# A change to a kernel

A Trainium2 kernel in Tile for eight cores. Each change is traced through the code before it is run; then its result is given, and at the end why.

## The inputs

From the reference program:

~~~python
kernel_name = 'mk_adaln_ffn_d1_seqx_r4_7fd389'
~~~

The reference program's inputs, by name, type and shape, before any split over the cores:

~~~text
x: bfloat16 [16, 256, 512]
cond_2048: bfloat16 [16, 512]
L0_cond_Wq: bfloat16 [256, 256]
L0_cond_Wk: bfloat16 [256, 256]
L0_cond_Wv: bfloat16 [256, 256]
L0_cond_b: bfloat16 [1]
L0_ffn_w_gate_up: bfloat16 [4096, 512]
L0_ffn_w_proj: bfloat16 [512, 2048]
~~~

## The kernel

This version passes the check below.

~~~python
import concourse.tile as tile
import concourse.bass as bass
from concourse import mybir
from concourse.masks import make_identity
BF = mybir.dt.bfloat16
F32 = mybir.dt.float32
I32 = mybir.dt.int32
U16 = mybir.dt.uint16
AF = mybir.ActivationFunctionType
ALU = mybir.AluOpType
AX = mybir.AxisListType
GROUP = [list(range(8))]
EPS = 1.1920928955078125e-07
SAFE = 300.0
def input_shard_spec():
    c = ("core_a", "core_b", "hbm")
    return {
        "x": (c, None, None),
        "cond_2048": (c, None),
        "L0_ffn_w_gate_up": (c, None),
        "L0_ffn_w_proj": (None, c),
    }
def kernel(tc, ins, outs):
    nc = tc.nc
    out = outs[0]
    x, cond = ins["x"], ins["cond_2048"]
    with tc.sbuf_pool(name="cs", bufs=1) as cs, \
         tc.sbuf_pool(name="wk", bufs=2) as wk, \
         tc.psum_pool(name="ps3", bufs=1) as ps3, \
         tc.psum_pool(name="ps1", bufs=2) as ps1, \
         tc.psum_pool(name="psV", bufs=1) as psV, \
         tc.psum_pool(name="psG", bufs=2) as psG, \
         tc.manual_schedule():
        wqkv = cs.tile([128, 3, 2, 256], BF, name="wqkv")
        xt = cs.tile([128, 4, 512], BF, name="xt")
        wg = cs.tile([128, 3072], BF, name="wg")
        mr = cs.tile([2, 512], BF, name="mr")
        xr = x[:, :, :].rearrange("b (k p) t -> p b k t", p=128)
        wsrc = ins["L0_ffn_w_gate_up"][:, :].rearrange("(a p) d -> p a d", p=128)
        wdst = wg[:, 0:2048].rearrange("p (a d) -> p a d", a=4)
        nc.scalar.dma_start(out=wqkv[:, 1, 0], in_=ins["L0_cond_Wk"][0:128, :])
        nc.scalar.dma_start(out=mr[:], in_=cond[:, :])
        nc.sync.dma_start(out=wqkv[:, 0, 0], in_=ins["L0_cond_Wq"][0:128, :])
        nc.sync.dma_start(out=xt[:, 0:2], in_=xr[:, 0])
        nc.sync.dma_start(out=wdst[:, 0:2], in_=wsrc[:, 0:2])
        for i, n in enumerate(("L0_cond_Wq", "L0_cond_Wk")):
            nc.sync.dma_start(out=wqkv[:, i, 1], in_=ins[n][128:256, :])
        nc.sync.dma_start(out=wqkv[:, 2], in_=ins["L0_cond_Wv"][:, :].rearrange("(a p) c -> p a c", p=128))
        nc.sync.dma_start(out=wdst[:, 2:4], in_=wsrc[:, 2:4])
        nc.sync.dma_start(out=xt[:, 2:4], in_=xr[:, 1])
        nc.sync.dma_start(out=wg[:, 2048:3072].rearrange("p (a d) -> p a d", a=4),
                          in_=ins["L0_ffn_w_proj"][:, :].rearrange("(a p) d -> p a d", p=128))
        warm = cs.tile([128, 512], BF, name="warm")
        nc.vector.memset(warm[:], 0.0)
        one = cs.tile([128, 1], F32, name="one")
        nc.vector.memset(one[:], 1.0)
        ones_bf = cs.tile([128, 1], BF, name="ones_bf")
        nc.vector.memset(ones_bf[:], 1.0)
        mhalf = cs.tile([128, 1], F32, name="mhalf")
        nc.vector.memset(mhalf[:], -0.5)
        tdum = cs.tile([128, 1], F32, name="tdum")
        nc.scalar.activation(tdum[:], one[:], AF.Exp)
        ident = cs.tile([128, 128], BF, name="ident")
        make_identity(nc, ident[:])
        pidx = cs.tile([128, 1], I32, name="pidx")
        nc.gpsimd.iota(pidx[:], pattern=[[0, 1]], base=0, channel_multiplier=1)
        jidx = cs.tile([128, 128], I32, name="jidx")
        nc.gpsimd.iota(jidx[:], pattern=[[1, 128]], base=0, channel_multiplier=0)
        ph = cs.tile([128, 1], I32, name="ph")
        nc.vector.tensor_scalar(ph[:], pidx[:], 4, None, op0=ALU.arith_shift_right)
        par = cs.tile([128, 1], I32, name="par")
        nc.vector.tensor_scalar(par[:], ph[:], 1, None, op0=ALU.bitwise_and)
        jh = cs.tile([128, 128], I32, name="jh")
        nc.vector.tensor_scalar(jh[:], jidx[:], 4, None, op0=ALU.arith_shift_right)
        phf = cs.tile([128, 1], F32, name="phf")
        nc.vector.tensor_copy(phf[:], ph[:])
        eo = cs.tile([128, 2], F32, name="eo")
        nc.vector.tensor_scalar(eo[:, 0:1], par[:], 0, None, op0=ALU.is_equal)
        nc.vector.tensor_scalar(eo[:, 1:2], par[:], 1, None, op0=ALU.is_equal)
        bdiag = cs.tile([128, 128], F32, name="bdiag")
        nc.vector.tensor_scalar(bdiag[:], jh[:], phf[:, 0:1], None, op0=ALU.is_equal)
        b64 = cs.tile([128, 128], BF, name="b64")
        nc.vector.memset(b64[:], 0.0)
        nc.vector.memset(b64[0:64, 0:64], 1.0)
        nc.vector.memset(b64[64:128, 64:128], 1.0)
        ones2 = cs.tile([2, 128], BF, name="ones2")
        nc.vector.memset(ones2[:], 1.0)
        wps = ps3.tile([128, 3, 512], F32, name="wps", tag="t3")
        for _ in range(7):
            nc.tensor.matmul(wps[:, 0], warm[:, 0:128], warm[:], start=True, stop=True)
        def warm_pe(n, pool, tag):
            d = pool.tile([128, 512], F32, name="warmps", tag=tag)
            for _ in range(n):
                nc.tensor.matmul(d[:], warm[:, 0:128], warm[:], start=True, stop=True)
        wT = cs.tile([128, 3, 2, 256], BF, name="wT")
        def wtrans(parts, pool, tag, copy):
            tp = pool.tile([128, len(parts), 2, 128], BF, name="tp", tag=tag)
            for n, (i, ob) in enumerate(parts):
                for cb in range(2):
                    nc.tensor.transpose(tp[:, n, cb], wqkv[:, i, ob, cb * 128:(cb + 1) * 128], ident[:])
            (i, ob), (j, ob2) = parts[0], parts[-1]
            if i == j:
                dst = wT[:, i].rearrange("p c (o f) -> p o c f", o=2)[:, ob:ob2 + 1]
            else:
                dst = wT[:, i:j + 1, :, ob * 128:(ob + 1) * 128]
            if copy is nc.scalar:
                nc.scalar.copy(dst, tp[:])
            else:
                copy.tensor_copy(dst, tp[:])
        mcol = cs.tile([128, 10], F32, name="mcol")
        eff = cs.tile([2, 512], BF, name="eff")
        gd = cs.tile([2, 2], BF, name="gd")
        def mask_a():
            a0 = cs.tile([2, 512], F32, name="a0")
            am = cs.tile([2, 1], F32, name="am")
            gv = cs.tile([2, 1], F32, name="gv")
            nc.vector.tensor_scalar(a0[:], mr[:], -1.0, 1.0, op0=ALU.mult, op1=ALU.add)
            nc.vector.tensor_reduce(out=am[:], in_=a0[:], op=ALU.min, axis=AX.X)
            nc.vector.tensor_scalar(eff[:], a0[:], am[:, 0:1], None, op0=ALU.is_equal)
            nc.vector.tensor_scalar(gv[:], am[:], 0.0, None, op0=ALU.is_equal)
            nc.vector.tensor_scalar(gd[:], ident[0:2, 0:2], gv[:, 0:1], None, op0=ALU.mult)
        def mask_b():
            mps = psV.tile([128, 10], F32, name="mps", tag="v")
            for kb in range(4):
                nc.tensor.matmul(mps[:, 2 * kb:2 * kb + 2], eff[:, kb * 128:(kb + 1) * 128], ident[0:2, 0:2],
                                 start=True, stop=True)
            nc.tensor.matmul(mps[:, 8:10], ones2[:], gd[:], start=True, stop=True)
            nc.scalar.copy(mcol[:], mps[:])
        qs, ks, vs, yT = {}, {}, {}, {}
        BV = dict(pool=psV, tag="v")
        BG = dict(pool=psG, tag="g")
        qst = {}
        def qk_mm(c, i, pool=psG, tag="g"):
            b, ob = divmod(c, 2)
            osl = slice(ob * 128, ob * 128 + 128)
            qp = pool.tile([128, 512], F32, name="qk"[i] + "p", tag=tag)
            for cb in range(2):
                nc.tensor.matmul(qp[:], wT[:, i, cb, osl], xt[:, 2 * b + cb], start=cb == 0, stop=cb == 1)
            return qp
        def gate(c, qm, km, dst, mid=None):
            qk = wk.tile([128, 1], F32, name="qk")
            nc.vector.tensor_mul(qk[:], qm[:], km)
            if mid:
                mid()
            bp = psV.tile([128, 1], F32, name="bp", tag="v")
            nc.tensor.matmul(bp[:], bdiag[:], qk[:], start=True, stop=True)
            nc.vector.scalar_tensor_tensor(dst[:], bp[:].broadcast_to([128, 2]), SAFE, eo[:],
                                           op0=ALU.is_le, op1=ALU.mult)
        def rmax(out, in_):
            nc.vector.tensor_reduce(out=out, in_=in_, op=ALU.max, axis=AX.X, apply_absolute_value=True)
        def gq(c):
            return mcol[:, 8 + c // 2:9 + c // 2]
        def q_part(c, bank):
            qp = qk_mm(c, 0, **bank)
            qs[c] = cs.tile([128, 512], BF, name=f"qt{c}")
            nc.vector.tensor_copy(qs[c][:], qp[:])
        kps = {}
        def k_mm(c, bank):
            kps[c] = qk_mm(c, 1, **bank)
        def k_evac(c):
            kp = kps[c]
            kr = wk.tile([128, 512], BF, name="kr")
            nc.vector.tensor_scalar(kr[:], kp[:], gq(c), None, op0=ALU.mult)
            qst.setdefault(c, {})["kr"] = kr
        def k_part(c, bank):
            k_mm(c, bank)
            k_evac(c)
        def q_max(c):
            qm = wk.tile([128, 1], F32, name="qm")
            rmax(qm[:], qs[c][:])
            qst.setdefault(c, {})["qm"] = qm
        def k_max(c):
            km = wk.tile([128, 1], F32, name="km")
            rmax(km[:], qst[c]["kr"][:])
            qst[c]["km"] = km
        def qkv_b(c, mid=None):
            kr, qm, km = (qst[c][n] for n in ("kr", "qm", "km"))
            g = wk.tile([128, 2], F32, name="g")
            gate(c, qm, km[:], g, mid)
            ke = cs.tile([128, 2, 512], BF, name=f"ke{c}")
            for p in range(2):
                nc.vector.tensor_scalar(ke[:, p], kr[:], g[:, p:p + 1], None, op0=ALU.mult)
            ks[c] = ke
        def qkv_first():
            qp = qk_mm(0, 0)
            kp = qk_mm(0, 1)
            mask_b()
            qt = cs.tile([128, 512], BF, name="qt0")
            kr = wk.tile([128, 512], BF, name="kr")
            qm = wk.tile([128, 1], F32, name="qm")
            km = wk.tile([128, 1], F32, name="km")
            rmax(qm[:], qp[:])
            rmax(km[:], kp[:])
            nc.scalar.copy(qt[:], qp[:])
            nc.scalar.activation(kr[:], kp[:], AF.Copy, scale=gq(0))
            qs[0], qst[0] = qt, dict(kr=kr, qm=qm, km=km)
        def vproj(b, h, pool=psG, tag="g"):
            if h == 0:
                va = cs.tile([128, 4, 16, 17], BF, name=f"va{b}")
                vs[b] = va
                nc.gpsimd.tensor_copy(va[:, :, :, 16],
                                      mcol[:, b:8:2].unsqueeze(2).broadcast_to([128, 4, 16]))
            va = vs[b]
            vp = pool.tile([128, 2, 16, 16], F32, name="vp", tag=tag)
            for j in range(2):
                tb = 2 * h + j
                for cb in range(2):
                    nc.tensor.matmul(vp[:, j].rearrange("p a d -> p (a d)"),
                                     xt[:, 2 * b + cb, tb * 128:(tb + 1) * 128], wT[:, 2, cb],
                                     start=cb == 0, stop=cb == 1)
            nc.vector.tensor_tensor(va[:, 2 * h:2 * h + 2, :, 0:16], vp[:],
                                    mcol[:, 4 * h + b:4 * h + b + 3:2].unsqueeze(2).unsqueeze(3)
                                    .broadcast_to([128, 2, 16, 16]), op=ALU.mult)
        sc, pt = {}, {}
        def scores(k):
            c, pr, kb = k // 8, (k % 8) // 4, k % 4
            t3 = ps3.tile([128, 3, 512], F32, name="t3")
            t1 = ps1.tile([128, 512], F32, name="t1")
            for i in range(4):
                r = 32 * i
                nc.tensor.matmul(t3[:, i] if i < 3 else t1[:], ks[c][r:r + 32, pr, kb * 128:(kb + 1) * 128],
                                 qs[c][r:r + 32], start=True, stop=True)
            sc[k] = (t3, t1)
        def exp_a(k):
            p = wk.tile([128, 4, 512], BF, name="p", bufs=9)
            nc.scalar.activation(p[:, 0:3], sc[k][0][:], AF.Exp, scale=0.25)
            pt[k] = p
        def exp_b(k):
            nc.scalar.activation(pt[k][:, 3], sc[k][1][:], AF.Exp, scale=0.25)
        pvt = {}
        def pv_head(c, pr, i):
            b, ob = divmod(c, 2)
            if i == 0:
                pvt[c, pr] = psV.tile([128, 4, 4, 17], F32, name="pv", tag="v")
            pv = pvt[c, pr]
            k0 = 8 * c + 4 * pr
            for qb in range(4):
                for kb in range(4):
                    nc.tensor.matmul(pv[:, qb, i], pt[k0 + kb][:, i, qb * 128:(qb + 1) * 128],
                                     vs[b][:, kb, 8 * ob + 2 * i + pr], start=kb == 0, stop=kb == 3)
            if i == 3:
                if pr == 0:
                    yT[c] = cs.tile([128, 4, 2, 64], BF, name=f"y{c}")
                y = yT[c]
                rc = wk.tile([128, 4, 4], F32, name="rc")
                nc.vector.reciprocal(rc[:], pv[:, :, :, 16])
                nc.vector.tensor_tensor(y[:, :, pr].rearrange("p q (h d) -> p q h d", d=16),
                                        pv[:, :, :, 0:16], rc[:].unsqueeze(3).broadcast_to([128, 4, 4, 16]),
                                        op=ALU.mult)
        WA = [cs.tile([128, 8, 1024], BF, name=f"WA{i}") for i in range(3)]
        wst = {}
        def w_load(i, evac, pool=psG, tag="g"):
            tp = pool.tile([128, 1024], BF, name="tpw", tag=tag)
            for j in range(8):
                if i < 2:
                    src = wg[:, (2 * i + j % 2) * 512 + (j // 2) * 128:][:, 0:128]
                else:
                    src = wg[:, 2048 + (j % 4) * 256 + (j // 4) * 128:][:, 0:128]
                nc.tensor.transpose(tp[:, j * 128:(j + 1) * 128], src, ident[:])
            raw = wk.tile([128, 1024], BF, name="wraw")
            ab = wk.tile([128, 1024], BF, name="wabs")
            wst[i] = [raw, ab]
            if evac == "act":
                nc.scalar.copy(raw[:], tp[:])
            else:
                nc.vector.tensor_copy(raw[:], tp[:])
                w_abs(i)
        def w_abs(i):
            raw, ab = wst[i]
            nc.vector.tensor_scalar(ab[:].bitcast(U16), raw[:].bitcast(U16), 0x7FFF, None, op0=ALU.bitwise_and)
        def w_scale(i, j, pool=psG, tag="g"):
            raw, ab = wst[i][0:2]
            if j == 0:
                wst[i].append(wk.tile([128, 1024], BF, name="whalf"))
            half = wst[i][2]
            sp = pool.tile([128, 512], F32, name="sp", tag=tag)
            nc.tensor.matmul(sp[:], b64[:], ab[:, j * 512:(j + 1) * 512], start=True, stop=True)
            nc.vector.tensor_scalar(half[:, j * 512:(j + 1) * 512], sp[:], 1.0 / 128.0, 0.5e-8,
                                    op0=ALU.mult, op1=ALU.max)
        def w_gt(i):
            raw, ab, half = wst[i]
            nc.vector.tensor_tensor(ab[:], ab[:], half[:], op=ALU.is_gt)
        def w_sign(i):
            raw, ab, half = wst[i]
            nc.vector.tensor_scalar(raw[:].bitcast(U16), raw[:].bitcast(U16), 0x8000, None, op0=ALU.bitwise_and)
            nc.vector.tensor_tensor(raw[:].bitcast(U16), raw[:].bitcast(U16), half[:].bitcast(U16),
                                    op=ALU.bitwise_or)
        def w_send(i, eng):
            raw, ab, half = wst[i]
            mine = cs.tile([128, 1024], BF, name=f"mine{i}")
            eng.tensor_tensor(mine[:], raw[:], ab[:], op=ALU.mult)
            with tc.collective(replica_groups=GROUP, shared_outs=[WA[i][:]], sems=1) as cc:
                inc = cc.remote_dma_broadcast_einops(WA[i][:], mine[:], remote_sem=cc.sems[0],
                                                     repeat="R p f -> S p R f")
                cc.wait_inc(cc.sems[0], inc, acquire=[WA[i][:]])
        hT, h2T, gut = {}, {}, {}
        HBS = ((0, 1, 4, 5), (8, 9, 12, 13), (2, 3, 6, 7), (10, 11, 14, 15))
        def gu_mm(hc, u, tail=False):
            c, pr = divmod(hc, 2)
            if pr == 0 and u == 0:
                hT[c] = wk.tile([128, 16, 128], BF, name="h")
                h2T[c] = wk.tile([128, 16, 128], BF, name="h2")
            if tail and u % 2:
                gt = ps1.tile([128, 512], F32, name="gu1", tag="t1")
            else:
                gt = psG.tile([128, 512], F32, name="gu", tag="g")
            gu = gt[:].rearrange("p (a f) -> p a f", a=8)
            ysl = yT[c][:, :, pr]
            for i in range(8):
                hb = HBS[u][i % 4]
                r = hb // 4 + (4 if i >= 4 else 0)
                wv = WA[(hb % 4) // 2][:, r].rearrange("p (k f) -> p k f", k=4)
                for kb in range(4):
                    nc.tensor.matmul(gu[:, i], wv[:, kb, (hb % 2) * 128:(hb % 2) * 128 + 128], ysl[:, kb],
                                     start=kb == 0, stop=kb == 3)
            gut[hc, u] = gu
        def gu_act(hc, u, last=False):
            c, pr = divmod(hc, 2)
            gu = gut[hc, u]
            th = wk.tile([128, 4, 64], BF, name="tanh", bufs=3)
            nc.scalar.activation(th[:], gu[:, 0:4], AF.Tanh)
            sl = wk.tile([128, 4, 64], BF, name="sl", bufs=3)
            nc.vector.scalar_tensor_tensor(sl[:], th[:], 1.0, gu[:, 0:4], op0=ALU.add, op1=ALU.mult)
            hd = hT[c][:, 4 * u:4 * u + 4].rearrange("p j (i e d) -> p j i e d", e=2, d=16)[:, :, :, pr]
            h2d = h2T[c][:, 4 * u:4 * u + 4].rearrange("p j (i e d) -> p j i e d", e=2, d=16)[:, :, :, pr]
            nc.vector.tensor_tensor(hd, sl[:].rearrange("p j (i d) -> p j i d", d=16),
                                    gu[:, 4:8].rearrange("p j (i d) -> p j i d", d=16), op=ALU.mult)
            (nc.vector if last else nc.gpsimd).tensor_tensor(h2d, hd, hd, op=ALU.mult)
        ppt, invt, sst = {}, {}, {}
        def sumsq(c, lo=0, hi=16, tail=False):
            if lo == 0:
                sst[c] = (ps1 if tail else psV).tile([128, 1], F32, name="ss", tag="t1" if tail else "v")
            ss = sst[c]
            for hb in range(lo, hi):
                nc.tensor.matmul(ss[:], h2T[c][:, hb], ones_bf[:], start=hb == 0, stop=hb == 15)
            if hi == 16:
                v = wk.tile([128, 1], F32, name="v")
                nc.vector.tensor_scalar(v[:], ss[:], 0.25 / 2048.0, EPS / 16.0, op0=ALU.mult, op1=ALU.add)
                inv = wk.tile([128, 1], F32, name="inv")
                nc.gpsimd.tensor_tensor(inv[:], v[:], mhalf[:], op=ALU.pow)
                invt[c] = inv
        def proj(c, lo, hi, d0, d1, pool=None, tag="v"):
            if lo == 0 and (c, d0) not in ppt:
                ppt[c, d0] = (pool or psV).tile([128, d1 - d0], F32, name="pp", tag=tag)[:]
            for j in range(lo, hi):
                hb = HBS[j // 4][j % 4]
                o = (hb % 2) * 512
                nc.tensor.matmul(ppt[c, d0], hT[c][:, j], WA[2][:, hb // 2, o + d0:o + d1],
                                 start=j == 0, stop=j == 15)
        ot = {}
        def scale_res(c, d0, d1):
            if c not in ot:
                ot[c] = cs.tile([128, 512], BF, name=f"o{c}")
            nc.vector.scalar_tensor_tensor(ot[c][:, d0:d1], ppt[c, d0], invt[c][:, 0:1], xt[:, c, d0:d1],
                                           op0=ALU.mult, op1=ALU.add)
        def projq(c, q):
            proj(c, 0, 16, q * 128, q * 128 + 128)
            scale_res(c, q * 128, q * 128 + 128)
        def send(c, d0=0, d1=512):
            b, ob = divmod(c, 2)
            every = cs.tile([128, 8, d1 - d0], BF, name=f"every{c}_{d0}")
            with tc.collective(replica_groups=GROUP, shared_outs=[every[:]], sems=1) as cc:
                inc = cc.remote_dma_broadcast_einops(every[:], ot[c][:, d0:d1], remote_sem=cc.sems[0],
                                                     repeat="R p f -> S p R f")
                cc.wait_inc(cc.sems[0], inc, acquire=[every[:]])
            dst = out[:, ob * 128:(ob + 1) * 128, d0:d1].rearrange("(r b) p t -> b p r t", b=2)
            nc.sync.dma_start(out=dst[b], in_=every[:])
        mask_a()
        wtrans([(0, 0)], psG, "g", nc.scalar)
        wtrans([(1, 0)], psG, "g", nc.scalar)
        for _ in range(2):
            nc.tensor.matmul(wps[:, 1], warm[:, 0:128], warm[:], start=True, stop=True)
        qkv_first()
        w_load(0, "act")
        qkv_b(0, lambda: wtrans([(0, 1), (1, 1)], ps1, "t1", nc.vector))
        wtrans([(2, 0), (2, 1)], ps1, "t1", nc.scalar)
        scores(0)
        w_abs(0)
        w_scale(0, 0)
        w_scale(0, 1)
        fill = {k: [] for k in range(64)}
        post = {k: [] for k in range(64)}
        def at(k, fn, *a, **kw):
            fill[k].append((fn, a, kw))
        at(1, warm_pe, 2, **BV)
        at(2, warm_pe, 2, **BV)
        at(4, warm_pe, 2, **BG)
        at(0, w_gt, 0)
        at(0, w_sign, 0)
        at(0, w_send, 0, nc.vector)
        at(0, vproj, 0, 0)
        at(0, vproj, 0, 1)
        at(1, w_load, 1, "dve")
        at(2, w_scale, 1, 0)
        at(2, w_scale, 1, 1)
        at(2, w_gt, 1)
        at(2, w_sign, 1)
        at(2, w_send, 1, nc.vector)
        at(3, q_part, 1, BG)
        at(3, k_mm, 1, BG)
        at(4, k_evac, 1)
        at(4, q_max, 1)
        at(4, k_max, 1)
        at(6, w_load, 2, "dve", **BV)
        at(7, w_scale, 2, 0, **BV)
        at(9, w_scale, 2, 1, **BV)
        at(9, w_gt, 2)
        at(10, k_part, 2, BV)
        at(10, w_sign, 2)
        at(10, w_send, 2, nc.vector)
        at(11, vproj, 1, 0, **BV)
        at(11, q_max, 2)
        at(12, k_max, 2)
        at(13, vproj, 1, 1, **BV)
        at(15, q_part, 3, BV)
        at(16, q_max, 3)
        at(19, k_part, 3, BV)
        at(19, k_max, 3)
        for c in range(2):
            at(8 * c + 14, sumsq, c)
        at(30, sumsq, 2)
        bg = {k: fill[k] for k in fill}
        fill = {k: [] for k in range(64)}
        for hc in range(8):
            c, pr = divmod(hc, 2)
            at(4 * hc + 4, pv_head, c, pr, 2)
            at(4 * hc + 4, pv_head, c, pr, 3)
        for k in range(40):
            fill[k].extend(bg[k])
        late = []
        for hc in range(8):
            for u in range(4):
                k = 4 * hc + 5 + u
                if k < 32:
                    at(k, gu_mm, hc, u)
                    post[k + 1].append((hc, u))
                else:
                    late.append((hc, u))
        for c, k in ((1, 5), (2, 12), (3, 20)):
            at(k, qkv_b, c)
        at(9, q_part, 2, BV)
        for c in range(3):
            for q, k in enumerate((14, 17, 18, 21)):
                if 8 * c + k < 32:
                    at(8 * c + k, projq, c, q)
            if c < 2:
                at(8 * c + 21, send, c)
        for hc in range(8):
            c, pr = divmod(hc, 2)
            at(4 * hc + 3, pv_head, c, pr, 0)
            at(4 * hc + 3, pv_head, c, pr, 1)
        for k in range(32):
            exp_a(k)
            for cu in post[k]:
                gu_act(*cu)
            exp_b(k)
            if k < 31:
                scores(k + 1)
            for fn, a, kw in fill[k]:
                fn(*a, **kw)
        for cu in post[32]:
            gu_act(*cu)
        for fn, a, kw in fill[32]:
            fn(*a, **kw)
        for q in range(1, 4):
            pool, tag = ((psG, "g"), (ps1, "t1"), (psV, "v"))[q - 1]
            proj(2, 0, 16, q * 128, q * 128 + 128, pool, tag)
            scale_res(2, q * 128, q * 128 + 128)
        send(2)
        prev = None
        for j, (hc, u) in enumerate(late):
            gu_mm(hc, u, tail=True)
            if prev:
                gu_act(*prev)
            prev = (hc, u)
        gu_act(*prev, last=True)
        proj(3, 0, 12, 0, 256)
        sumsq(3, 0, 12, tail=True)
        sumsq(3, 12, 16, tail=True)
        proj(3, 12, 16, 0, 256)
        scale_res(3, 0, 256)
        send(3, 0, 256)
        proj(3, 0, 16, 256, 512, pool=psG, tag="g")
        scale_res(3, 256, 512)
        send(3, 256, 512)
~~~

## The check

Each version is built for the chip and then run in the instruction-level simulator with its race detector on. The run must end, and the outputs must be finite and agree with the reference within bounds. A version can fail by a data race, a semaphore race, a deadlock, NaN or inf, wrong values, a read of memory that it has not written, or a refusal by the build. The simulator fills memory that was never written with NaN and refuses most reads of bytes that still belong to an earlier tile. Tile gives a tile its slot at its first write; tiles of one tag take their slots in the order in which the code first writes them, while other ready work may be reordered; a deadlock over slots is found when the kernel is built.

## Change 1, to the kernel above

~~~diff
--- before.py
+++ after.py
@@ -85,6 +85,8 @@
         nc.vector.memset(b64[64:128, 64:128], 1.0)
         ones2 = cs.tile([2, 128], BF, name="ones2")
         nc.vector.memset(ones2[:], 1.0)
+        idf2 = cs.tile([2, 2], F32, name="idf2")
+        nc.vector.tensor_copy(idf2[:], ident[0:2, 0:2])
         wps = ps3.tile([128, 3, 512], F32, name="wps", tag="t3")
         for _ in range(7):
             nc.tensor.matmul(wps[:, 0], warm[:, 0:128], warm[:], start=True, stop=True)
@@ -129,7 +131,7 @@
         qs, ks, vs, yT = {}, {}, {}, {}
         BV = dict(pool=psV, tag="v")
         BG = dict(pool=psG, tag="g")
-        qst = {}
+        qst, gs, unsafe = {}, {}, {}
         def qk_mm(c, i, pool=psG, tag="g"):
             b, ob = divmod(c, 2)
             osl = slice(ob * 128, ob * 128 + 128)
@@ -175,7 +177,8 @@
             qst[c]["km"] = km
         def qkv_b(c, mid=None):
             kr, qm, km = (qst[c][n] for n in ("kr", "qm", "km"))
-            g = wk.tile([128, 2], F32, name="g")
+            g = cs.tile([128, 2], F32, name=f"g{c}")
+            gs[c] = g
             gate(c, qm, km[:], g, mid)
             ke = cs.tile([128, 2, 512], BF, name=f"ke{c}")
             for p in range(2):
@@ -194,6 +197,12 @@
             nc.scalar.copy(qt[:], qp[:])
             nc.scalar.activation(kr[:], kp[:], AF.Copy, scale=gq(0))
             qs[0], qst[0] = qt, dict(kr=kr, qm=qm, km=km)
+        def flag(c):
+            n = psV.tile([1, 1], F32, name="nsafe", tag="v")
+            for j in range(4):
+                nc.tensor.matmul(n[:], gs[c + j // 2][:, j % 2:j % 2 + 1], one[:], start=j == 0, stop=j == 3)
+            unsafe[c] = cs.tile([1, 1], I32, name=f"unsafe{c}")
+            nc.vector.tensor_scalar(unsafe[c][:], n[:], 255.5, None, op0=ALU.is_lt)
         def vproj(b, h, pool=psG, tag="g"):
             if h == 0:
                 va = cs.tile([128, 4, 16, 17], BF, name=f"va{b}")
@@ -247,6 +256,43 @@
                 nc.vector.tensor_tensor(y[:, :, pr].rearrange("p q (h d) -> p q h d", d=16),
                                         pv[:, :, :, 0:16], rc[:].unsqueeze(3).broadcast_to([128, 4, 4, 16]),
                                         op=ALU.mult)
+        def exact_attention(c):
+            b, ob = divmod(c, 2)
+            kp = qk_mm(c, 1, **BV)
+            mx = wk.tile([128, 4, 512], BF, name="mx", tag="p", bufs=9)
+            kx, qh, px, pxt = (mx[:, n] for n in range(4))
+            nc.vector.tensor_scalar(kx, kp[:], gq(c), None, op0=ALU.mult)
+            bias = wk.tile([2, 512], BF, name="bias", bufs=1)
+            nc.vector.tensor_scalar(bias[:], eff[:], -1.0, 1e30, op0=ALU.add, op1=ALU.mult)
+            sel = wk.tile([2, 128], BF, name="sel", bufs=1)
+            nc.vector.tensor_scalar(sel[:], ones2[:], idf2[:, b:b + 1], None, op0=ALU.mult)
+            for h in range(8):
+                i, pr = divmod(h, 2)
+                nc.vector.tensor_scalar(qh, qs[c][:], bdiag[:, 16 * h:16 * h + 1], None, op0=ALU.mult)
+                for qb in range(4):
+                    sp = psV.tile([128, 512], F32, name="sx", tag="v")
+                    nc.tensor.matmul(sp[:], qh[:, qb * 128:(qb + 1) * 128], kx, start=True, stop=False)
+                    nc.tensor.matmul(sp[:], sel[:], bias[:], start=False, stop=True)
+                    nm = wk.tile([128, 1], F32, name="nm", bufs=1)
+                    nc.vector.tensor_reduce(out=nm[:], in_=sp[:], op=ALU.max, axis=AX.X)
+                    nc.vector.tensor_scalar(nm[:], nm[:], -0.25, None, op0=ALU.mult)
+                    nc.scalar.activation(px, sp[:], AF.Exp, bias=nm[:, 0:1], scale=0.25)
+                    tp = psV.tile([128, 4, 128], BF, name="pxt", tag="v")
+                    for kb in range(4):
+                        nc.tensor.transpose(tp[:, kb], px[:, kb * 128:(kb + 1) * 128], ident[:])
+                    nc.vector.tensor_copy(pxt, tp[:].rearrange("p k q -> p (k q)"))
+                    pv = psV.tile([128, 17], F32, name="pvx", tag="v")
+                    for kb in range(4):
+                        nc.tensor.matmul(pv[:], pxt[:, kb * 128:(kb + 1) * 128], vs[b][:, kb, 8 * ob + h], start=kb == 0, stop=kb == 3)
+                    rc = wk.tile([128, 1], F32, name="rcx", bufs=1)
+                    nc.vector.reciprocal(rc[:], pv[:, 16:17])
+                    nc.vector.tensor_scalar(yT[c][:, qb, pr, 16 * i:16 * i + 16], pv[:, 0:16], rc[:, 0:1], None,
+                                            op0=ALU.mult)
+        def exact_ffn(c, parts):
+            for pr in parts:
+                for u in range(4):
+                    gu_mm(2 * c + pr, u, bank=BV)
+                    gu_act(2 * c + pr, u)
         WA = [cs.tile([128, 8, 1024], BF, name=f"WA{i}") for i in range(3)]
         wst = {}
         def w_load(i, evac, pool=psG, tag="g"):
@@ -295,12 +341,14 @@
                 cc.wait_inc(cc.sems[0], inc, acquire=[WA[i][:]])
         hT, h2T, gut = {}, {}, {}
         HBS = ((0, 1, 4, 5), (8, 9, 12, 13), (2, 3, 6, 7), (10, 11, 14, 15))
-        def gu_mm(hc, u, tail=False):
+        def gu_mm(hc, u, tail=False, bank=None):
             c, pr = divmod(hc, 2)
-            if pr == 0 and u == 0:
+            if pr == 0 and u == 0 and c not in hT:
                 hT[c] = wk.tile([128, 16, 128], BF, name="h")
                 h2T[c] = wk.tile([128, 16, 128], BF, name="h2")
-            if tail and u % 2:
+            if bank:
+                gt = bank["pool"].tile([128, 512], F32, name="gux", tag=bank["tag"])
+            elif tail and u % 2:
                 gt = ps1.tile([128, 512], F32, name="gu1", tag="t1")
             else:
                 gt = psG.tile([128, 512], F32, name="gu", tag="g")
@@ -336,9 +384,9 @@
             if hi == 16:
                 v = wk.tile([128, 1], F32, name="v")
                 nc.vector.tensor_scalar(v[:], ss[:], 0.25 / 2048.0, EPS / 16.0, op0=ALU.mult, op1=ALU.add)
-                inv = wk.tile([128, 1], F32, name="inv")
-                nc.gpsimd.tensor_tensor(inv[:], v[:], mhalf[:], op=ALU.pow)
-                invt[c] = inv
+                if c not in invt:
+                    invt[c] = cs.tile([128, 1], F32, name=f"inv{c}")
+                nc.gpsimd.tensor_tensor(invt[c][:], v[:], mhalf[:], op=ALU.pow)
         def proj(c, lo, hi, d0, d1, pool=None, tag="v"):
             if lo == 0 and (c, d0) not in ppt:
                 ppt[c, d0] = (pool or psV).tile([128, d1 - d0], F32, name="pp", tag=tag)[:]
@@ -438,13 +486,37 @@
                     late.append((hc, u))
         for c, k in ((1, 5), (2, 12), (3, 20)):
             at(k, qkv_b, c)
+            if c != 2:
+                at(k + 1, flag, c - 1)
         at(9, q_part, 2, BV)
         for c in range(3):
             for q, k in enumerate((14, 17, 18, 21)):
                 if 8 * c + k < 32:
                     at(8 * c + k, projq, c, q)
-            if c < 2:
-                at(8 * c + 21, send, c)
+        def exact01():
+            with tc.If(nc.values_load(unsafe[0][0:1, 0:1], min_val=0, max_val=1) == 1):
+                for c in range(2):
+                    for d in (hT, h2T):
+                        hx = wk.tile([128, 4, 512], BF, name="hx", tag="p", bufs=9)
+                        d[c] = hx[:].rearrange("p a (b t) -> p (a b) t", b=4)
+                    exact_attention(c)
+                    exact_ffn(c, (0, 1))
+                    sumsq(c)
+                    for q in range(4):
+                        del ppt[c, 128 * q]
+                        projq(c, q)
+            send(0)
+            send(1)
+        def exact23():
+            with tc.If(nc.values_load(unsafe[2][0:1, 0:1], min_val=0, max_val=1) == 1):
+                exact_attention(2)
+                exact_ffn(2, (0, 1))
+                sumsq(2)
+                del ppt[2, 0]
+                projq(2, 0)
+                exact_attention(3)
+                exact_ffn(3, (0,))
+        at(29, exact01)
         for hc in range(8):
             c, pr = divmod(hc, 2)
             at(4 * hc + 3, pv_head, c, pr, 0)
@@ -462,6 +534,7 @@
             gu_act(*cu)
         for fn, a, kw in fill[32]:
             fn(*a, **kw)
+        exact23()
         for q in range(1, 4):
             pool, tag = ((psG, "g"), (ps1, "t1"), (psV, "v"))[q - 1]
             proj(2, 0, 16, q * 128, q * 128 + 128, pool, tag)
~~~

### Trace

1. Hunks in the diff's order.
- `idf2` [2,2] F32 in `cs`, copied from `ident`.
- `gs` and `unsafe` are new dicts.
- `g` moves from `wk` to `cs` as `g{c}`.
- `flag(c)` adds a [1,1] PSUM tile on tag "v", four matmuls and an I32 [1,1] tile.
- `exact_attention` uses psV tag "v", wk tag "p" (9 slots), and new tags `bias`, `sel`, `nm`, `rcx` with one slot each.
- `exact_ffn` calls `gu_mm` with bank BV.
- `gu_mm` gains `bank` and the test `c not in hT`.
- `inv` becomes a `cs` tile per c.
- `flag` is scheduled at 6 and 21. `send(0)` and `send(1)` move into `exact01` at 29. `exact23` follows fill[32].

2. Does `flag` compute the right condition? `eo` holds a 1 in exactly one of two columns per partition, so a safe c gives `g` a total of 128. The loop takes `gs[c + j // 2][:, j % 2:j % 2 + 1]`: j=0,1 give both columns of c, and j=2,3 those of c+1. All safe sums to 256, and one zeroed row gives 255, below 255.5. Start at j=0 and stop at j=3 form one group in one bank. Both operands are F32, as with `bdiag` and `qk`; the output is one partition.

3. Are `gs[0..3]` written before `flag`? `gs[0]` comes from the direct `qkv_b(0, ...)`, `gs[1]` from step 5, `gs[2]` from 12, `gs[3]` from 20. The test `c != 2` leaves `flag(0)` at 6 and `flag(2)` at 21. Each follows its producers.

4. Does `nsafe` cut into a live tile of tag "v", which has one slot? A `pv` tile lives from the end of fill[4hc+3] to the front of fill[4hc+4]. At 6 the list is `w_load(2)` on BV, `gu_mm(0,1)`, `flag(0)`; the `tpw` tile is copied inside `w_load`. At 7 `w_scale` opens and closes its `sp` before `pv_head`, which was appended last. At 21 `flag(2)` precedes `projq(0,3)`, and pv for hc=4 ended at 20. No tile is straddled.

5. What is live on tag "v" at 29? The list is `gu_mm(6,0)` on psG, `projq(1,3)`, then `exact01`; `at(29, exact01)` runs after the projq entries. hc=6 finished its `pv` at 28 and hc=7 starts at 31. `sumsq(2)` and `projq(2,0)` come at 30. The slot is free at the If. The `gut[6,0]` tile and `scores(30)` are live across it, but in psG, ps3 and ps1, which the block never allocates: `exact_ffn` passes `bank=BV`.

6. Inside the block, can the single "v" slot cycle on itself? Trip h=0, qb=0: `sx` is written by two matmuls, read by the reduce and the Exp, and is then dead. `pxt` takes the slot, four transposes, one copy, dead. `pvx` follows, then reciprocal and scale. No tile is needed after its successor's first write. `kp` is consumed by `kx` before the first `sx`. In `exact_ffn` each `gux` is read by its own `gu_act` before the next `gu_mm`. The last trip h=7, qb=3 is the same.

7. Tag "p" with nine slots: the block first-writes `mx`, hT's `hx`, h2T's `hx`, for two c, six tiles in all. Live at 29 are p28 and p29, because hc=6 consumed p24 to p27 by 28. Two plus six is eight at most. Does p31 then collide? A strict ring would hand p31 the slot of p28, which is read until 32. Tile is described as taking slots from a free pool, and the block's six tiles are dead by then: `hT[0]` and `hT[1]` are not read after the If, and the sends read `ot`. A slot is therefore available.

8. Shapes of `hx`: [128,4,512] split with b=4 gives t=128, so [128,16,128], equal to the old `h`. Slicing in `gu_act`, `proj` and `sumsq` works on that view. In `exact01` the entry exists, so `c not in hT` skips the old tag "h". For c=2 in `exact23`, and pr=0 of c=3, the existing h tiles are rewritten.

9. Is the attention arithmetic legal and right? `bdiag[:, 16*h]` selects partitions 16h to 16h+15. `sel` is one on row b, so the second matmul adds 0 or -1e30 by key. Exp takes scale 0.25 and a [128,1] bias `nm` of -0.25·max. V index `8 * ob + h` equals 8ob+2i+pr, and the destination `yT[c][:, qb, pr, 16 * i:16 * i + 16]` matches the layout in `pv_head`. `idf2` is F32, matching its pointer use. The bf16 transposes write contiguous runs of 128, the form the Trainium skill calls exact.

10. Dict keys: `del ppt[c, 128 * q]` needs four entries for c=0 and 1. Their steps are 14, 17, 18, 21 and 22, 25, 26, 29, all done by 29. `ppt[2, 0]` is made at 30, before `exact23`. `hT[3]` exists from 29; late (6,3) then repeats one block.

11. If the branch is not taken, does anything outside read a tile that only the block writes? Sends read `ot[0]` and `ot[1]`, written by `scale_res` earlier. `invt[2]` is written at 30 and `yT[3]` by 32. If it is taken, the same persistent tiles are overwritten, and `invt` in `cs` cannot lose a slot in between.

12. SBUF in bytes. `cs` before: weights, x, mask, constants, wT and mask scratch 24256; qt 4096; ke 8192; va 4352; y 4096; WA 49152; mine 6144; o 4096; every 32768. That is 137152. Added: idf2 32, g 128, unsafe 64, inv 128, giving 137504. `wk`: qk, kr, qm, km 2240; p 36864; rc 128; three w tags 12288; h and h2 16384; tanh and sl 3072; v 64; new 1344. That is 72384. Total 209888, against about 208 KiB in the Trainium skill's SBUF page, leaving about 2,900. PSUM stays at 3+2+1+2 = 8 banks.

13. `values_load` reads `unsafe`, an SBUF I32 whose value is 0 or 1 from `is_lt`, within its bounds. How it and `tc.If` act under `tc.manual_schedule` is not printed. Moving `send(0)` from 21 to 29 leaves its own semaphore and `every0_0` with it.

14. Weighing: no certain fault found. The riskiest new access is the six tag "p" tiles at 29, closed by `bufs=9` with only p28 and p29 live; next comes the tight SBUF total, which still fits. The forecast is a pass, with residual doubt over the conditional block.

Verdict before the run: it passes the check (chance of passing: 72 in 100).

### Result

The version passed the check.

## Why change 1 passed

A near version read memory that it had not written, or went out of bounds:

~~~text
concourse.bass_interp.WorkerFailure: Worker process crashed during simulation: 1 (exit code 1), 2 (exit code 1), 3 (exit code 1), 4 (exit code 1), 5 (exit code 1), 6 (exit code 1), 7 (exit code 1), 8 (exit code 1)
Worker 1 raised RuntimeError: Attempt to read data for sbuf tensor inv_5831 (id: 456) accessed memory that's potentially conflicting with
- inv_1790 (line 387, id: 156)
(The other workers' errors are in this exception's `raised`, and on stderr.)
~~~

From that version to this one:

~~~diff
--- before.py
+++ after.py
@@ -385,7 +385,7 @@
                 v = wk.tile([128, 1], F32, name="v")
                 nc.vector.tensor_scalar(v[:], ss[:], 0.25 / 2048.0, EPS / 16.0, op0=ALU.mult, op1=ALU.add)
-                inv = wk.tile([128, 1], F32, name="inv")
-                nc.gpsimd.tensor_tensor(inv[:], v[:], mhalf[:], op=ALU.pow)
-                invt[c] = inv
+                if c not in invt:
+                    invt[c] = cs.tile([128, 1], F32, name=f"inv{c}")
+                nc.gpsimd.tensor_tensor(invt[c][:], v[:], mhalf[:], op=ALU.pow)
         def proj(c, lo, hi, d0, d1, pool=None, tag="v"):
             if lo == 0 and (c, d0) not in ppt:
~~~

The easiest break was `exact23`: inside its `tc.If` it calls `sumsq(2)`, and after the If `scale_res(2, ...)` for q = 1 to 3 reads `invt[2]` on either path. Python runs both the arm and the code after it while building, whatever the flag is at run time.

In the near version `inv = wk.tile(...)` and `invt[c] = inv` made the name point at a tile that only the arm writes. With the branch not taken, that tile's slot still holds an older `inv`. The message fits this: `inv_5831` was read where `inv_1790` conflicts. Likely the first is the arm's tile for c = 2 and the second an earlier `inv` in one of the two `wk` slots; the message does not name the reading instruction.

Here `if c not in invt:` keeps the tile that `sumsq(2)` wrote at step 30, outside any arm, and the arm's `nc.gpsimd.tensor_tensor(invt[c][:], ...)` only overwrites it. Its `cs` name `inv{c}` gives it a slot of its own. The starting kernel used the `wk` form safely: no If stood there, so every `inv` was written before its read.

The rule comes from the code and the message: a tile read after a conditional must be written on every path.

On a chip. No chip run of this version is shown, and a pass in the simulator leaves that open.

The trace in hindsight. Step 11 decided it: it asked what a skipped branch leaves unwritten and answered with "`invt[2]` is written at 30" and the move to `cs`. Step 14 ranked the tag "p" tiles above it, though the near run failed on `inv`.

Step 2 rests on a case that cannot occur: "one zeroed row gives 255". `bdiag` gives all 16 partitions of a head the same sum, so one failing head removes 16 and leaves 240, still below 255.5.

Step 12 recounts to 209888 and about 2,900 to spare. The pass settles step 7's reliance on a free pool: a strict ring would give p31 the slot of p28, whose reader needs p31. It also settles step 13's unseen `values_load` and `tc.If` for the build and this run. No run shown establishes that the arms were executed.

To carry over. When a helper that allocates a tile and rebinds a dict entry is called inside a `tc.If`, check each later read of that entry for the path that skips the arm. The entry must name a tile that is written on every path.
